# A change to a kernel

A Trainium2 kernel in raw Bass. Each change is traced through the code before it is run; then its result is given, and at the end why.

## The inputs

From the reference program:

~~~python
kernel_name = 'mk_xattn_ffn_d4_seqx_r4_f92e62'
~~~

The reference program's inputs, by name, type and shape:

~~~text
x: float32 [4, 1024, 256]
ctx_1024: float32 [4, 77, 256]
mask_1x1xSxS2_ik0: int32 [1, 1, 1024, 77]
L0_xattn_Wq: float32 [256, 256]
L0_xattn_bq: float32 [256]
L0_xattn_Wk: float32 [256, 256]
L0_xattn_bk: float32 [256]
L0_xattn_Wv: float32 [256, 256]
L0_xattn_bv: float32 [256]
L0_xattn_Wo: float32 [256, 256]
L0_xattn_bo: float32 [256]
L0_ffn_signatures_raw: float32 [64, 256]
L0_ffn_knot_values: float32 [8]
L0_ffn_temperature: float32 [1]
L0_ffn_compress_w1: float32 [256, 64]
L0_ffn_compress_b1: float32 [64]
L0_ffn_compress_w2: float32 [64, 2]
L0_ffn_compress_b2: float32 [2]
L0_ffn_spline_w1: float32 [64, 2, 16]
L0_ffn_spline_b1: float32 [64, 16]
L0_ffn_spline_w2: float32 [64, 16, 1]
L0_ffn_spline_b2: float32 [64, 1]
L0_ffn_directions: float32 [64, 256]
L0_ffn_norm_gamma: float32 [256]
L0_ffn_norm_beta: float32 [256]
L0_ffn_output_scale: float32 [1]
L1_xattn_Wq: float32 [256, 256]
L1_xattn_bq: float32 [256]
L1_xattn_Wk: float32 [256, 16]
L1_xattn_bk: float32 [16]
L1_xattn_Wv: float32 [256, 16]
L1_xattn_bv: float32 [16]
L1_xattn_Wo: float32 [256, 256]
L1_xattn_bo: float32 [256]
L1_ffn_router: float32 [256, 8]
L1_ffn_experts_gate: float32 [8, 256, 128]
L1_ffn_experts_up: float32 [8, 256, 128]
L1_ffn_experts_down: float32 [8, 128, 256]
L1_ffn_shared_gate: float32 [256, 256]
L1_ffn_shared_up: float32 [256, 256]
L1_ffn_shared_down: float32 [256, 256]
L2_xattn_w1_w: float32 [256, 256]
L2_xattn_w1_b: float32 [256]
L2_xattn_w2_w: float32 [256, 512]
L2_xattn_w2_b: float32 [256]
L2_ffn_group_centroids: float32 [8, 256]
L2_ffn_expert_centroids: float32 [32, 256]
L2_ffn_bias: float32 [32]
L2_ffn_wg: float32 [32, 256, 512]
L2_ffn_wu: float32 [32, 256, 512]
L2_ffn_wd: float32 [32, 512, 256]
L2_ffn_sg: float32 [256, 512]
L2_ffn_su: float32 [256, 512]
L2_ffn_sd: float32 [512, 256]
L3_xattn_w_out: float32 [256, 256]
L3_xattn_b_out: float32 [256]
L3_ffn_w1: float32 [1024, 256]
L3_ffn_conv_w: float32 [1024, 1, 3]
L3_ffn_conv_b: float32 [1024]
L3_ffn_w2: float32 [256, 1024]
~~~

## The kernel

This version passes the check below. Parts that the changes do not touch are left out, as marked.

~~~python
import concourse.bass as bass
from concourse import mybir
from contextlib import ExitStack
import numpy as np
f32 = mybir.dt.float32
bf16 = mybir.dt.bfloat16
i32 = mybir.dt.int32
u32 = mybir.dt.uint32
f32r = mybir.dt.float32r
ALU = mybir.AluOpType
ACT = mybir.ActivationFunctionType
AX = mybir.AxisListType.X
P = 128
B, S, D = 4, 1024, 256
KC = D // P
CTX, CTXP = 77, 80
# ... lines 17 to 21 left out
TOK = TT * P
# ... lines 23 to 26 left out
E2, G2, K2, HE = 32, 8, 4, 512
CAP = int(B * S / E2 * K2 * 1.25)
CT = CAP // P
# ... lines 30 to 34 left out
NPR = LAG + 1
UNITS = KC * TT
FFN2 = HE // P
# ... lines 38 to 47 left out
class Sems:
    def __init__(self, nc, ctx):
        self.nc, self.ctx, self.all = nc, ctx, []
    def one(self, name):
        s = self.ctx.enter_context(self.nc.semaphore(name))
        self.all.append(s.num)
        return s
    def pair(self, name):
        return [self.one(f"{name}{g}") for g in range(G)]
    def rezero(self):
        for n in sorted(self.all):
            if n - 1 not in self.all:
                m = n
                while m + 1 in self.all:
                    m += 1
                self.nc.gpsimd.sem_clear(range(n, m + 1))
        self.nc.all_engine_barrier()
# ... lines 65 to 68 left out
def build(nc, a, out):
    top = ExitStack()
    with top:
# ... lines 72 to 76 left out
        def sbt(name, shape, dt=f32, ctx=top):
            return ctx.enter_context(nc.sbuf_tensor(name, shape, dt))
        GP = [top.enter_context(nc.psum_tensor(f"GP{g}", [P, 1024], f32)) for g in range(G)]
        SC = [top.enter_context(nc.psum_tensor(f"SC{g}", [P, 1024], f32)) for g in range(G)]
        ident = sbt("ident", [P, P])
# ... lines 82 to 90 left out
        both = ExitStack()
        with both:
            late_in, zero_in = both.enter_context(nc.semaphore("late_in")), both.enter_context(nc.semaphore("zero_in"))
            W = shared_buffers(sbt, both)
# ... lines 95 to 148 left out
def three_products(nc, out, lhs, rhs, start, stop):
    for n, (l, r) in enumerate(((0, 0), (0, 1), (1, 0))):
        last = nc.tensor.matmul(out, lhs[l], rhs[r], start=start and n == 0, stop=stop and n == 2)
    return last
# ... lines 153 to 193 left out
def attention_dve(nc, dve, T, sm, n, link, SC):
    for slot in range(UNITS + 1):
        for g in range(G):
            u = slot
            if u < UNITS:
                src, pr = four_heads(SC[g][:, :]), heads(T[f"PR{u % NPR}"][g][:, :, :])
# ... lines 200 to 241 left out
SPLIT_WEIGHTS = (("wg1", KC, E1 * DE), ("wu1", KC, E1 * DE), ("wd1", E1 + KC, D), ("wsg1", KC, D), ("wsu1", KC, D),
# ... lines 243 to 256 left out
    w["before"] = sb("before", [P, P], bf16)
    w["onesb"] = sb("onesb", [P, P], bf16)
    return w
def attention_layers(W, late_in, zero_in, xmid, nc, a, sbt, GP, SC, ident, identb, onesf, headof, blockhead, eps, x1, buf, oute, slots, gates, out):
    ctx = ExitStack()
    with ctx:
# ... lines 263 to 267 left out
        router1, route2, iota32, count, ctxT, before, onesb = (W[n] for n in ("router1", "route2", "iota32", "count", "ctxT", "before", "onesb"))
# ... lines 269 to 296 left out
        HG = two("HG", [P, TOK])
# ... lines 298 to 311 left out
        with pre:
# ... lines 313 to 321 left out
            block = pre.enter_context(nc.Block())
# ... lines 323 to 345 left out
            def _(sp):
                for n, (dst, src) in enumerate(loads):
                    full = dst[:, :, :] if len(dst.shape) == 3 else dst[:, :]
                    sp.dma_start(full, src).then_inc(loaded, 16)
                for dst, src in parts:
                    sp.dma_start(dst, src).then_inc(loaded, 16)
                sp.wait_ge(zeroed, 1)
                first = [(ctxT[:, :, 0:CTX], ctxTv[0])] + [(Xin[g][:, :, :], xv[0, g]) for g in range(G)]
                for dst, src in first:
                    sp.dma_start(dst, src).then_inc(first_in, 16)
                for dst, src in late_loads(a, W):
                    sp.dma_start(dst, src).then_inc(late_in, 16)
                for e in range(NZERO):
                    sp.dma_start(buf[e * P * ZR * ZREP:(e + 1) * P * ZR * ZREP, :].rearrange("(p z r) n -> p z (r n)", p=P, r=ZR),
                                 bc_at(zeros[:, :], 1, ZREP))\
                        .then_inc(zero_in, 16)
                sp.wait_ge(first_in, 16 * len(first))
# ... lines 363 to 423 left out
            def _(act):
                act.wait_ge(loaded, 16 * nload)
                nc.scalar.activation(csq[:, :], cen[:, :], ACT.Square, accum_out=cn[:, :]).then_inc(cached, 1)
                act.wait_ge(cached, 1)
                nc.scalar.activation(cn[:, :], cn[:, :], ACT.Sqrt).then_inc(rooted, 1)
            @block.tensor
            def _(pe):
                pe.wait_ge(made, 1)
                pe.wait_ge(quant, 1)
                for k in range(KC):
                    last = nc.tensor.transpose(GP[0][:, k * NT:(k + 1) * NT], sgs[:, k * P:(k + 1) * P], ident[0:NT, 0:NT])
                last.then_inc(tr, 1)
                pe.wait_ge(norm, 1)
                n = G2 + E2
                for k in range(KC):
                    last = nc.tensor.transpose(GP[1][:, k * n:(k + 1) * n], cen[:, k * P:(k + 1) * P], ident[0:n, 0:n])
                last.then_inc(tr, 1)
        sm.rezero()
        with nc.Fori(0, B) as b:
            rnd = ExitStack()
# ... lines 444 to 454 left out
                    def _(sp):
                        nextb = (b + 1) % B
                        sp.wait_ge(kv_psum, 2)
                        sp.dma_start(ctxT[:, :, 0:CTX], ctxTv[bass.ds(nextb, 1)].squeeze(0)).then_inc(ctx_in, 16)
                        for g in range(G):
                            sp.wait_ge(sm["x_bias"][g], 1)
                            sp.wait_ge(sm["xn_ready"][g], 1)
                            sp.dma_start(Xin[g][:, :, :], xv[bass.ds(nextb, 1), g].squeeze(0)).then_inc(sm["x_in"][g], 16)
                        for g in range(G):
                            sp.wait_ge(sm["x_done"][g], 1)
                            sp.dma_start(xmidv[bass.ds(b, 1), g].squeeze(0), T["X"][g][:, :, :]).then_inc(sm["x_out"][g], 16)
                        sp.wait_ge(ctx_in, 16)
                        for g in range(G):
                            sp.wait_ge(sm["x_in"][g], 16)
                            sp.wait_ge(sm["x_out"][g], 16)
                    @block.gpsimd
                    def _(pool):
                        def add_row(g, row, ready, need):
                            pool.wait_ge(ready[g], need)
                            x = T["X"][g][:, :, :]
                            nc.gpsimd.tensor_tensor(x, x, bc_at(row[:, :], 1, TT), ALU.add).then_inc(sm["x_bias"][g], 1)
                        for g in range(G):
                            nc.gpsimd.tensor_tensor(T["X"][g][:, :, :], Xin[g][:, :, :], bc_at(bo0r[:, :], 1, TT), ALU.add).then_inc(sm["x_bias"][g], 1)
                        attention_pool(nc, pool, T, sm, 0)
                        for g in range(G):
                            add_row(g, betar, sm["xn_ready"], 2)
                        for g in range(G):
                            add_row(g, bo1r, sm["xn_ready"], 3)
                        attention_pool(nc, pool, T, sm, 1)
# ... lines 484 to 769 left out
def feed_forward_layers(W, late_in, zero_in, xmid, nc, a, sbt, GP, SC, ident, identb, onesf, headof, blockhead, eps, x1, buf, oute, slots, gates, out):
    ctx = ExitStack()
    with ctx:
# ... lines 773 to 782 left out
        high, low = ({n: sb(f"{n}_{part}", [P, k, c], f32r) for n, k, c in SPLIT_WEIGHTS} for part in ("hi", "lo"))
# ... lines 784 to 786 left out
        HG, HF = two("HG", [P, TOK]), two("HF", [P, TOK])
        Xin = two("Xin", [P, TT, D])
        ctxN = sb("ctxN", [CTXP, D])
        w1_2, w2_2, router1, route2, b1_2c, b2_2r, bias2r, iota32, count, ctxT, before, onesb = (
            W[n] for n in ("w1_2", "w2_2", "router1", "route2", "b1_2c", "b2_2r", "bias2r", "iota32", "count", "ctxT", "before", "onesb"))
# ... lines 792 to 808 left out
        with pre:
# ... lines 810 to 813 left out
            with nc.Block() as block:
                @block.sync
                def _(sp):
                    sp.dma_start(ctxT[:, :, 0:CTX], ctxTv[0]).then_inc(first_in, 16)
                    sp.dma_start(ctxN[0:CTX, :], a["ctx"][0]).then_inc(first_in, 16)
                    for g in range(G):
                        sp.dma_start(Xin[g][:, :, :], xmidv[0, g]).then_inc(first_in, 16)
                    sp.wait_ge(first_in, 16 * (2 + G))
                @block.scalar
                def _(act):
                    act.wait_ge(late_in, 16 * nlate)
                    for n, _, _ in SPLIT_WEIGHTS:
                        nc.scalar.activation(high[n][:, :, :], W[n], ACT.Copy).then_inc(split_high, 1)
                def low_halves(engine, eng, mine):
                    for i, (n, _, _) in enumerate(SPLIT_WEIGHTS):
                        if (n in by_pool) == mine:
                            engine.wait_ge(split_high, i + 1)
                            eng.tensor_tensor(low[n][:, :, :], W[n], high[n][:, :, :].bitcast(f32), ALU.subtract).then_inc(split_low, 1)
                @block.vector
                def _(dve):
                    for g in range(G):
                        nc.vector.memset(T["PR0"][g][:, :, :], 0.0)
                        nc.vector.memset(coef[g][:, :, :], 1.0)
                    low_halves(dve, nc.vector, False)
                @block.gpsimd
                def _(pool):
                    low_halves(pool, nc.gpsimd, True)
            sm.rezero()
        scattered = [ctx.enter_context(nc.semaphore(f"scattered{g}")) for g in range(G)]
        with nc.Fori(0, B) as b:
            rnd = ExitStack()
            with rnd:
# ... lines 846 to 851 left out
                vchain, achain, ctx_in, stored = (sm_all.one("f_" + n) for n in ("vchain", "achain", "ctx_in", "stored"))
                with nc.Block() as block:
                    @block.sync
                    def _(sp):
                        nextb = (b + 1) % B
                        for g in range(G):
                            sp.wait_ge(sm["x_copied"][g], 1)
                            sp.wait_ge(sm["xn_ready"][g], 1)
                            sp.dma_start(Xin[g][:, :, :], xmidv[bass.ds(nextb, 1), g].squeeze(0)).then_inc(sm["x_in"][g], 16)
                        for g in range(G):
                            sp.wait_ge(sm["ot_psum"][g], 1)
                        sp.dma_start(ctxT[:, :, 0:CTX], ctxTv[bass.ds(nextb, 1)].squeeze(0)).then_inc(ctx_in, 16)
                        sp.dma_start(ctxN[0:CTX, :], a["ctx"][bass.ds(nextb, 1)].squeeze(0)).then_inc(ctx_in, 16)
                        for g in range(G):
                            sp.wait_ge(sm["slots_ready"][g], 1)
                            sp.dma_start(slots[bass.ds(b * G + g, 1)].squeeze(0), slot_out[g][:, :, :].rearrange("p t k -> p (t k)")).then_inc(stored, 16)
                            sp.dma_start(gates[bass.ds(b * G + g, 1)].squeeze(0), gk[g][:, :, :].rearrange("p t k -> p (t k)")).then_inc(stored, 16)
                            sp.wait_ge(sm["dn_taken"][g], E1 + KC + FFN2)
                            sp.dma_start(x1v[bass.ds(b, 1), g].squeeze(0), T["X"][g][:, :, :]).then_inc(sm["x_out"][g], 16)
                        sp.wait_ge(ctx_in, 32)
                        sp.wait_ge(stored, 16 * 2 * G)
                        for g in range(G):
                            sp.wait_ge(sm["x_in"][g], 16)
                            sp.wait_ge(sm["x_out"][g], 16)
                    @block.gpsimd
                    def _(pool):
# ... lines 878 to 886 left out
                        def low_hidden(q):
                            for g in range(G):
                                hi, lo = Hs[g][q % 2]
                                pool.wait_ge(sm["h_high"][g], q + 1)
                                nc.gpsimd.tensor_tensor(lo[:, :], HF[g][:, :], hi[:, :].bitcast(f32), ALU.subtract).then_inc(sm["h_low"][g], 1)
# ... lines 892 to 915 left out
                    def _(act):
# ... lines 917 to 940 left out
                        def split_xt():
                            for g in range(G):
                                act.wait_ge(sm["xt_ready"][g], nxt[g])
                                nc.scalar.activation(XTs[g][0][:, :, :], T["XT"][g][:, :, :], ACT.Copy).then_inc(sm["xt_high"][g], 1)
                        def gated_steps(base, count, between=None):
                            for e in range(count):
                                q = base + e
                                for g in range(G):
                                    act.wait_ge(sm["gu_psum"][g], q + 1)
                                    if q:
                                        act.wait_ge(sm["h_mult"][g], q)
                                    nc.scalar.activation(HG[g][:, :], SC[g][:, 0:TOK], ACT.Silu).then_inc(sm["silu_ready"][g], 1)
                                if e == 0 and between is not None:
                                    between()
                                for g in range(G):
                                    act.wait_ge(sm["h_mult"][g], q + 1)
                                    if q >= 2:
                                        act.wait_ge(sm["dn_psum"][g], q - 1)
                                    nc.scalar.activation(Hs[g][q % 2][0][:, :], HF[g][:, :], ACT.Copy).then_inc(sm["h_high"][g], 1)
# ... lines 960 to 971 left out
                        for g in range(G):
                            act.wait_ge(sm["pt_psum"][g], 1)
                            nc.scalar.activation(T["PT"][g][:, :], GP[g][0:CTXP, 0:TOK], ACT.Copy).then_inc(sm["pt_ready"][g], 1)
                        for g in range(G):
                            act.wait_ge(sm["ot_psum"][g], 1)
                            nc.scalar.activation(T["OT"][g][:, :, :].rearrange("p k n -> p (k n)"), GP[g][:, :], ACT.Copy).then_inc(sm["ot_ready"][g], 1)
# ... lines 978 to 990 left out
                    def _(pe):
# ... lines 992 to 1017 left out
                        def gated(base, count, nsplit, between, gate_w, up_w, down_w):
                            def down(e):
                                q = base + e
                                for g in range(G):
                                    pe.wait_ge(sm["h_low"][g], q + 1)
                                    if q:
                                        pe.wait_ge(sm["dn_taken"][g], q)
                                    for t in range(TT):
                                        last = three_products(nc, GP[g][:, t * D:(t + 1) * D], [h[:, t * P:(t + 1) * P] for h in Hs[g][q % 2]],
                                                              [down_w(w, e) for w in WS], True, True)
                                    last.then_inc(sm["dn_psum"][g], 1)
                            for e in range(count):
                                q = base + e
                                for g in range(G):
                                    if e == 0:
                                        pe.wait_ge(sm["xt_low"][g], nsplit)
                                    if q:
                                        pe.wait_ge(sm["h_mult"][g], q)
# ... lines 1036 to 1039 left out
                                    last.then_inc(sm["gu_psum"][g], 1)
# ... lines 1041 to 1111 left out
                    @block.vector
                    def _(dve):
# ... lines 1114 to 1128 left out
                        def take_down(base, count, weight, low, between=None):
# ... lines 1130 to 1132 left out
                            def take(e):
                                for g in range(G):
                                    dve.wait_ge(sm["dn_psum"][g], base + e + 1)
# ... lines 1136 to 1138 left out
                                    last.then_inc(sm["dn_taken"][g], 1)
                                    dve.wait_ge(sm["dn_taken"][g], base + e + 1)
                            for e in range(count):
                                q = base + e
                                for g in range(G):
# ... lines 1144 to 1146 left out
                                    tt(HF[g][:, :], HG[g][:, :], SC[g][:, TOK:2 * TOK], ALU.mult).then_inc(sm["h_mult"][g], 1)
                                if low:
                                    for g in range(G):
                                        hi, lo = Hs[g][q % 2]
                                        dve.wait_ge(sm["h_high"][g], q + 1)
                                        tt(lo[:, :], HF[g][:, :], hi[:, :].bitcast(f32), ALU.subtract).then_inc(sm["h_low"][g], 1)
# ... lines 1153 to 1161 left out
                        for g in range(G):
# ... lines 1163 to 1166 left out
                            tt(prob[g][:, :, :], prob[g][:, :, :], bc_last(m1[g][:, :], E1), ALU.subtract).then_inc(sm["sub_ready"][g], 1)
# ... lines 1168 to 1186 left out
                        for g in range(G):
                            dve.wait_ge(sm["scores_ready"][g], 1)
                            src = SC[g][:, 0:TT * CTXP].rearrange("p (t k) -> p t k", k=CTXP)[:, :, 0:CTX]
                            link(nc.vector.reduce_max(T["mx"][g][:, 0:TT], src, AX))
                            tt(T["PR0"][g][:, 0:TT, 0:CTX], src, bc_last(T["mx"][g][:, 0:TT], CTX), ALU.subtract).then_inc(sm["shifted"][g], 1)
# ... lines 1192 to 1196 left out
                        for g in range(G):
# ... lines 1198 to 1201 left out
                            n = G2 + E2
# ... lines 1203 to 1219 left out
                            for t in range(TT):
                                e4 = rsc[g][:, t, G2:].rearrange("p (g e) -> p g e", g=G2)
                                last = tt(e4, e4, bc_last(gm[g][:, t, :], E2 // G2), ALU.mult)
                            link(last)
                            for t in range(TT):
                                e4 = rsc[g][:, t, G2:].rearrange("p (g e) -> p g e", g=G2)
                                last = tt(e4, e4, bc_last(gmb[g][:, t, :], E2 // G2), ALU.add)
# ... lines 1227 to 1234 left out
                            for t in range(TT):
                                last = tt(oh4[g][:, t, :, :], bc_at(iota32[:, :], 1, K2), bc_last(idxf[g][:, t, 0:K2], E2), ALU.is_equal)
# ... lines 1237 to 1239 left out
                            tt(gk[g][:, :, :], top8[g][:, :, 0:K2], bc_last(top8[g][:, :, 0], K2), ALU.subtract).then_inc(sm["g_sub"][g], 1)
                        def places():
                            for g in range(G):
                                dve.wait_ge(sm["pos_psum"][g], 1)
                                last = tt(Mf[g][:, :, :], GP[g][:, 0:TT * E2].rearrange("p (t e) -> p t e", e=E2), bc_at(count[:, :], 1, TT), ALU.add)
                                if g == G - 1:
                                    link(last)
                                    last = tt(count[:, :], count[:, :], GP[g][:, TT * E2:(TT + 1) * E2], ALU.add)
                                last.then_inc(sm["pos_taken"][g], 1)
                                dve.wait_ge(sm["pos_taken"][g], 1)
                            for g in range(G):
                                for t in range(TT):
                                    last = tt(ohp[g][:, t, :, :], oh4[g][:, t, :, :], bc_at(Mf[g][:, t, :], 1, K2), ALU.mult)
                                link(last)
                                link(nc.vector.reduce_sum(pos[g][:, :, :], ohp[g][:, :, :, :], AX))
                                link(tsc(keep[g][:, :, :], pos[g][:, :, :], float(CAP), None, ALU.is_lt))
                                base = slot[g][:, :, :]
                                link(tsc(base, idxf[g][:, :, 0:K2], float(CAP), None, ALU.mult))
                                link(tt(place[g][:, :, :], base, pos[g][:, :, :], ALU.add))
                                link(tsc(far[g][:, :, :], keep[g][:, :, :], -1e6, 1e6, ALU.mult, ALU.add))
                                link(tt(place[g][:, :, :], place[g][:, :, :], far[g][:, :, :], ALU.add))
                                nc.vector.tensor_copy(slot_in[g][:, :, :], place[g][:, :, :]).then_inc(sm["places_ready"][g], 1)
                                link(tsc(pos[g][:, :, :], pos[g][:, :, :], float(CAP - 1), None, ALU.min))
                                link(tt(base, base, pos[g][:, :, :], ALU.add))
                                link(nc.vector.tensor_copy(slot_out[g][:, :, :], base))
                                dve.wait_ge(sm["g_exp"][g], 1)
                                link(nc.vector.reduce_sum(m1[g][:, :], gk[g][:, :, :], AX))
                                link(nc.vector.reciprocal(m1[g][:, :], m1[g][:, :]))
                                link(tt(gk[g][:, :, :], gk[g][:, :, :], bc_last(m1[g][:, :], K2), ALU.mult))
# ... lines 1269 to 1275 stand in the diff
    ctx = ExitStack()
    with ctx:
        def two(name, shape, dt=f32):
            return [sbt(f"{name}_{i}", shape, dt, ctx) for i in range(2)]
# ... lines 1280 to 1286 stand in the diff
        rowsin, rowsout = two("rowsin", [P, CT, D]), two("rowsout", [P, CT, D])
        gate_w = [[w[:, 0, :].rearrange("p (k n) -> p k n", k=KC) for w in Wsp[i]] for i in range(2)]
        up_w = [[w[:, 1, :].rearrange("p (k n) -> p k n", k=KC) for w in Wsp[i]] for i in range(2)]
        down_w = [[w[:, 2, :].rearrange("p (h n) -> p h n", h=FFN2) for w in Wsp[i]] for i in range(2)]
        NU = FFN2 * NCH
# ... lines 1292 to 1457 stand in the diff
    EARLY = 0
    PH = 3
    BT = G * TT
    with ctx:
        def sb(name, shape, dt=f32):
            return sbt(name, shape, dt, ctx)
        def two(name, shape, dt=f32):
            return [sb(f"{name}_{g}", shape, dt) for g in range(G)]
        T = {}
        for name, shape in (("X", [P, TT, D]), ("XN", [P, TT, D]), ("XT", [P, KC, TOK]), ("OT", [P, KC, TOK]),
                            *((f"PR{i}", [P, HH, CTXP]) for i in range(NPR)), ("PT", [P, 2, BLK, P]), ("stats", [P, TT, 6]),
                            ("mv", [P, TT, 2]), ("sd", [P, TT]), ("rstd", [P, TT]), ("nw", [P, TT]), ("mx", [P, HH]),
                            *((f"rs{i}", [P, HH]) for i in range(NPR))):
            T[name] = two("L3" + name, shape)
        wo3, bo3r = sb("wo3", [P, KC, D]), sb("bo3r", [P, D])
        w1q, w2q = sb("w1q", [P, KC, DHID], f32r), sb("w2q", [P, NHC, D], bf16)
# ... lines 1474 to 1499 left out
        gathered = [ctx.enter_context(nc.semaphore(f"gathered{g}")) for g in range(G)]
# ... lines 1501 to 1517 left out
        def gather(g, t, picks):
            for k in picks:
                nc.gpsimd.indirect_dma_start(picked[g][:, t, k, :], None, oute[:, :],
                                             bass.IndirectOffsetOnAxis(ap=so[g][:, t, k:k + 1], axis=0)).then_inc(gathered[g], 16)
        pre = ExitStack()
        with pre:
            sm = Sems(nc, pre)
            loaded, summed, vchain, total, padded, slots_in, first_in, mask_in, ctx_in = (
                sm.one("p3_" + n) for n in ("loaded", "summed", "vchain", "total", "padded", "slots_in", "first_in", "mask_in", "ctx_in"))
            w1f = SL[:, 0:KC, :]
            w2f = SL[:, KC:KC + 2, :].rearrange("p a b -> p (a b)").rearrange("p (k d) -> p k d", d=D)
            part = sbt("part", [P, 2], ctx=pre)
            ws = sbt("ws", [P, 2], ctx=pre)
            with nc.Block() as block:
                @block.sync
                def _(sp):
# ... lines 1534 to 1537 left out
                    for dst, src in loads:
                        sp.dma_start(dst, src).then_inc(loaded, 16)
# ... lines 1540 to 1542 left out
                    ctx = [(ctxT[:, :, 0:CTX], ctxTv[0])]
                    ctx += [(ctxrows[p0:p0 + n, j, :], a["ctx"][0, c0:c0 + n, :]) for j, p0, c0, n in pieces]
                    for dst, src in ctx:
                        sp.dma_start(dst, src).then_inc(ctx_in, 16)
# ... lines 1547 to 1549 left out
                    for dst, src in first:
                        sp.dma_start(dst, src).then_inc(first_in, 16)
                    sp.wait_ge(first_in, 16 * len(first))
                @block.gpsimd
                def _(pool):
                    pool.wait_ge(slots_in, 16 * G)
                    for g in range(G):
                        for t in range(TT):
                            gather(g, t, range(K2))
                    for g in range(G):
                        pool.wait_ge(gathered[g], 16 * TT * K2)
                @block.vector
                def _(dve):
# ... lines 1563 to 1577 left out
                    for i, wm in enumerate((wm1, wm2)):
                        link(nc.vector.tensor_scalar(wm[:, :], GP[0][:, i:i + 1], 1.0 / (D * DHID), 1e-5, ALU.mult, ALU.max))
                        link(nc.vector.reciprocal(ws[:, i:i + 1], wm[:, :]))
                    for i, (w, q) in enumerate(((w1f, w1q[:, :, :]), (w2f, w2q[:, :, :]))):
                        link(nc.vector.tensor_scalar(w, w, ws[:, i:i + 1], MAGIC, ALU.mult, ALU.add))
                        link(nc.vector.tensor_scalar(w, w, MAGIC, -1.0, ALU.subtract, ALU.max))
# ... lines 1584 to 1592 left out
                @block.tensor
                def _(pe):
                    pe.wait_ge(summed, 1)
                    nc.tensor.matmul(GP[0][:, 0:2], onesf[:, :], part[:, :], start=True, stop=True).then_inc(total, 1)
            sm.rezero()
        with nc.Fori(0, B) as b:
            rnd = ExitStack()
            with rnd:
                sa = Sems(nc, rnd)
                sm = {n: sa.pair("l3_" + n) for n in ATTENTION_SEMS + (
                    "x_in", "x_out", "gates_in", "slots_in", "var_ready", "sd_ready", "xn_ready", "xt_psum", "xt_ready", "y_psum", "x_bias",
                    "xq_ready", "xq_high", "xq_low", "h_psum", "z0_ready", "z_ready", "s_ready",
                    "am_ready", "amt_psum", "s2_psum", "o_psum", "o_ready")}
                vchain, pchain, ctx_in, s2_ready, amx, pooled, rounded, q_ready = (
                    sa.one("l3_" + n) for n in ("vchain", "pchain", "ctx_in", "s2_ready", "amx", "pooled", "rounded", "q_ready"))
                with nc.Block() as block:
                    @block.sync
                    def _(sp):
                        nextb = (b + 1) % B
                        sp.dma_start(ctxT[:, :, 0:CTX], ctxTv[bass.ds(nextb, 1)].squeeze(0)).then_inc(ctx_in, 16)
                        for j, p0, c0, n in pieces:
                            sp.dma_start(ctxrows[p0:p0 + n, j, :], a["ctx"][bass.ds(nextb, 1), c0:c0 + n, :].squeeze(0)).then_inc(ctx_in, 16)
                        for g in range(G):
                            sp.dma_start(so[g][:, :, :].rearrange("p t k -> p (t k)"), slotv[bass.ds(nextb, 1), g].squeeze(0)).then_inc(sm["slots_in"][g], 16)
                        for g in range(G):
                            sp.dma_start(gk3[g][:, :, :].rearrange("p t k -> p (t k)"), gatev[bass.ds(nextb, 1), g].squeeze(0)).then_inc(sm["gates_in"][g], 16)
                        for g in range(G):
                            sp.wait_ge(sm["x_bias"][g], 1)
                            sp.wait_ge(sm["xn_ready"][g], 1)
                            sp.dma_start(Xin[g][:, :, :], x1v[bass.ds(nextb, 1), g].squeeze(0)).then_inc(sm["x_in"][g], 16)
                        for g in range(G):
                            sp.wait_ge(sm["o_ready"][g], 1)
                            sp.dma_start(ov[bass.ds(b, 1), g].squeeze(0), T["X"][g][:, :, :]).then_inc(sm["x_out"][g], 16)
                        for g in range(G):
                            sp.wait_ge(sm["x_out"][g], 16)
                    @block.gpsimd
                    def _(pool):
# ... lines 1630 to 1642 left out
                        def combine(g):
                            pool.wait_ge(sm["x_in"][g], 16)
# ... lines 1645 to 1656 left out
                    def _(act):
# ... lines 1658 to 1662 left out
                        for g in range(G):
                            act.wait_ge(sm["xt_psum"][g], 1)
                            nc.scalar.activation(T["XT"][g][:, :, :].rearrange("p k n -> p (k n)"), GP[g][:, :], ACT.Copy).then_inc(sm["xt_ready"][g], 1)
# ... lines 1666 to 1668 left out
                        for g in range(G):
                            act.wait_ge(sm["xt_psum"][g], 2)
                            nc.scalar.activation(XQ[g][0][:, :, :].rearrange("p k n -> p (k n)"), GP[g][:, :], ACT.Copy).then_inc(sm["xq_high"][g], 1)
                        for h in range(NHC):
                            z = Z[h % 2]
                            act.wait_ge(sm["h_psum"][h % 2], h // 2 + 1)
                            if h >= 2:
                                act.wait_ge(sm["s_ready"][h % 2], h // 2)
                            nc.scalar.activation(z[:, :], SC[h % 2][:, :], ACT.Identity, bias=cbc[:, h:h + 1], scale=cwc[:, h, 1:2]).then_inc(sm["z0_ready"][h % 2], 1)
                            if h:
                                p = h - 1
                                act.wait_ge(sm["z_ready"][p % 2], p // 2 + 1)
                                nc.scalar.activation(SL[:, p, :], Z[p % 2][:, :], ACT.Silu).then_inc(sm["s_ready"][p % 2], 1)
                        p = NHC - 1
                        act.wait_ge(sm["z_ready"][p % 2], p // 2 + 1)
                        nc.scalar.activation(SL[:, p, :], Z[p % 2][:, :], ACT.Silu).then_inc(sm["s_ready"][p % 2], 1)
                        for g in range(G):
                            act.wait_ge(sm["s2_psum"][g], 1)
                            nc.scalar.activation(S2B[:, g * TOK:(g + 1) * TOK], GP[g][:, 0:TOK], ACT.Copy).then_inc(s2_ready, 1)
# ... lines 1688 to 1693 left out
                    def _(pe):
# ... lines 1695 to 1700 left out
                        attention_pe(nc, pe, T, sm, 0, T["XT"], lambda g: pe.wait_ge(sm["xt_ready"][g], 1), Kbd, Vbd, SC, GP, ident,
# ... lines 1702 to 1743 left out
                    def _(dve):
# ... lines 1745 to 1773 left out
                        for g in range(G):
                            dve.wait_ge(sm["xq_high"][g], 1)
                            hi, lo = (v[:, :, :].rearrange("p k n -> p (k n)") for v in XQ[g])
                            tt(lo, GP[g][:, :], hi.bitcast(f32), ALU.subtract).then_inc(sm["xq_low"][g], 1)
# ... lines 1778 to 1782 left out
                        for i in range(2):
                            dve.wait_ge(sm["s_ready"][i], NHC // 2)
# ... lines 1785 to 1852 left out
~~~

## The check

Each version is built for the chip and then run in the instruction-level simulator with its race detector on. The run must end, and the outputs must be finite and agree with the reference within bounds. A version can fail by a data race, a semaphore race, a deadlock, NaN or inf, wrong values, a read of memory that it has not written, or a refusal by the build. The simulator fills memory that was never written with NaN and refuses most reads of bytes that still belong to an earlier tile.

## Change 1, to the kernel above

~~~diff
--- before.py
+++ after.py
@@ -1269,7 +1269,6 @@
                                 tt(gk[g][:, :, :], gk[g][:, :, :], keep[g][:, :, :], ALU.mult).then_inc(sm["slots_ready"][g], 1)
                         take_down(E1 + KC, FFN2, lambda g, t, e: 1.0, True, places)
                 sm_all.rezero()
-EU = 16
 NCH = 2
 CC = CAP // NCH
 def experts(nc, a, sbt, GP, SC, ident, identb, onesf, headof, blockhead, eps, x1, buf, oute, slots, gates, out):
@@ -1280,7 +1279,6 @@
         NW = 3
         Wraw = two("Wraw", [P, NW, KC * HE])
         Wsp = [[sbt(f"W{part}_{i}", [P, NW, KC * HE], f32r, ctx) for part in ("hi", "lo")] for i in range(2)]
-        XE = sbt("XE", [P, KC, CAP], f32, ctx)
         Xsp = [[sbt(f"X{part}_{i}", [P, KC, CAP], f32r, ctx) for part in ("hi", "lo")] for i in range(2)]
         Hsp = [[sbt(f"H{part}_{i}", [P, FFN2, CAP], f32r, ctx) for part in ("hi", "lo")] for i in range(2)]
         SG, HF = two("SG", [P, CC]), two("HF", [P, CC])
@@ -1292,166 +1290,163 @@
         DOWN_AT, ROWS_AT = 1, 3
         rowsv = buf.rearrange("(e t p) d -> e p t d", p=P, t=CT)
         outv = oute.rearrange("(e t p) d -> e p t d", p=P, t=CT)
-        with nc.Fori(0, E2 // EU) as r:
-            rnd = ExitStack()
-            with rnd:
-                sa = Sems(nc, rnd)
-                t_psum, t_ready, gu_psum, s_ready, h_mult, h_made, dn_psum, dn_taken, w_high, w_split, x_high, x_split, x_low, h_high = (
-                    sa.one("e_" + n) for n in ("t_psum", "t_ready", "gu_psum", "s_ready", "h_mult", "h_made", "dn_psum", "dn_taken",
-                                               "w_high", "w_split", "x_high", "x_split", "x_low", "h_high"))
-                w_in, x_in, stored = sa.pair("e_w_in"), sa.pair("e_x_in"), sa.pair("e_stored")
-                with nc.Block() as block:
-                    @block.sync
-                    def _(sp):
-                        def load(j):
-                            e, i = r * EU + j, j % 2
-                            if j >= 2:
-                                sp.wait_ge(t_psum, j - 1)
-                            sp.dma_start(rowsin[i][:, :, :], rowsv[bass.ds(e, 1)].squeeze(0)).then_inc(x_in[i], 16)
-                            if j >= 2:
-                                sp.wait_ge(w_split, j - 1)
-                            for n, w in enumerate((a["L2_wg"], a["L2_wu"], a["L2_wd"])):
-                                k = FFN2 if n == 2 else KC
-                                sp.dma_start(Wraw[i][:, n, :].rearrange("p (k n) -> p k n", k=k),
-                                             w.rearrange("e (k p) n -> e p k n", p=P)[bass.ds(e, 1)].squeeze(0)).then_inc(w_in[i], 16)
-                        load(0)
-                        for j in range(EU):
-                            if j + 1 < EU:
-                                load(j + 1)
-                            if j:
-                                sp.wait_ge(dn_taken, j)
-                                sp.dma_start(outv[bass.ds(r * EU + j - 1, 1)].squeeze(0), rowsout[(j - 1) % 2][:, :, :]).then_inc(stored[(j - 1) % 2], 16)
-                        sp.wait_ge(dn_taken, EU)
-                        sp.dma_start(outv[bass.ds(r * EU + EU - 1, 1)].squeeze(0), rowsout[(EU - 1) % 2][:, :, :]).then_inc(stored[(EU - 1) % 2], 16)
-                        for i in range(2):
-                            sp.wait_ge(stored[i], 16 * (EU // 2))
-                    @block.tensor
-                    def _(pe):
-                        def transpose_rows(j):
-                            pe.wait_ge(x_in[j % 2], 16 * (j // 2 + 1))
-                            if j >= 2:
-                                pe.wait_ge(dn_taken, j - 1)
-                            for k in range(KC):
-                                for t in range(CT):
-                                    last = nc.tensor.transpose(GP[k][:, t * P:(t + 1) * P], rowsin[j % 2][:, t, k * P:(k + 1) * P], ident[:, :])
-                            last.then_inc(t_psum, 1)
-                        def down(j):
-                            i = j % 2
-                            pe.wait_ge(h_made, (j + 1) * NU)
-                            pe.wait_ge(t_ready, min(j + 2, EU))
+        rnd = ExitStack()
+        with rnd:
+            sa = Sems(nc, rnd)
+            t_psum, x_high, x_low, gu_psum, s_ready, h_mult, h_high, h_made, dn_psum, dn_taken, w_high, w_split = (
+                sa.one("e_" + n) for n in ("t_psum", "x_high", "x_low", "gu_psum", "s_ready", "h_mult", "h_high", "h_made", "dn_psum",
+                                           "dn_taken", "w_high", "w_split"))
+            w_in, x_in, stored = sa.pair("e_w_in"), sa.pair("e_x_in"), sa.pair("e_stored")
+            with nc.Block() as block:
+                @block.sync
+                def _(sp):
+                    def load(j):
+                        i = j % 2
+                        if j >= 2:
+                            sp.wait_ge(t_psum, j - 1)
+                        sp.dma_start(rowsin[i][:, :, :], rowsv[j]).then_inc(x_in[i], 16)
+                        if j >= 2:
+                            sp.wait_ge(w_split, NW * (j - 1))
+                        for n, w in enumerate((a["L2_wg"], a["L2_wu"], a["L2_wd"])):
+                            k = FFN2 if n == 2 else KC
+                            sp.dma_start(Wraw[i][:, n, :].rearrange("p (k n) -> p k n", k=k),
+                                         w.rearrange("e (k p) n -> e p k n", p=P)[j]).then_inc(w_in[i], 16)
+                    load(0)
+                    for j in range(E2):
+                        if j + 1 < E2:
+                            load(j + 1)
+                        if j:
+                            sp.wait_ge(dn_taken, j)
+                            sp.dma_start(outv[j - 1], rowsout[(j - 1) % 2][:, :, :]).then_inc(stored[(j - 1) % 2], 16)
+                    sp.wait_ge(dn_taken, E2)
+                    sp.dma_start(outv[E2 - 1], rowsout[(E2 - 1) % 2][:, :, :]).then_inc(stored[(E2 - 1) % 2], 16)
+                    for i in range(2):
+                        sp.wait_ge(stored[i], 16 * (E2 // 2))
+                @block.tensor
+                def _(pe):
+                    def transpose_rows(j):
+                        pe.wait_ge(x_in[j % 2], 16 * (j // 2 + 1))
+                        if j >= 2:
+                            pe.wait_ge(dn_taken, j - 1)
+                        for k in range(KC):
                             for t in range(CT):
-                                o = (GP[0] if t < 4 else GP[1])[:, (t % 4) * D:(t % 4 + 1) * D]
-                                for h in range(FFN2):
-                                    last = three_products(nc, o, [v[:, h, t * P:(t + 1) * P] for v in Hsp[i]], [w[:, h, :] for w in down_w[i]],
-                                                          h == 0, h == FFN2 - 1)
-                            last.then_inc(dn_psum, 1)
-                        transpose_rows(0)
-                        for j in range(EU):
-                            i = j % 2
-                            pe.wait_ge(w_split, j + 1)
-                            pe.wait_ge(x_split, j + 1)
-                            pe.wait_ge(x_low, j + 1)
-                            for u in range(NU):
-                                h, n = u // NCH, u % NCH
-                                q = j * NU + u
-                                if q >= 2:
-                                    pe.wait_ge(h_mult, q - 1)
-                                for o, W in ((0, gate_w[i]), (512, up_w[i])):
-                                    for k in range(KC):
-                                        last = three_products(nc, SC[u % 2][:, o:o + CC], [w[:, k, h * P:(h + 1) * P] for w in W],
-                                                              [x[:, k, n * CC:(n + 1) * CC] for x in Xsp[i]], k == 0, k == KC - 1)
-                                last.then_inc(gu_psum, 1)
-                                if u == DOWN_AT and j:
-                                    down(j - 1)
-                                if u == ROWS_AT and j + 1 < EU:
-                                    transpose_rows(j + 1)
-                        down(EU - 1)
-                    @block.scalar
-                    def _(act):
-                        def take_rows(j):
+                                last = nc.tensor.transpose(GP[k][:, t * P:(t + 1) * P], rowsin[j % 2][:, t, k * P:(k + 1) * P], ident[:, :])
+                        last.then_inc(t_psum, 1)
+                    def down(j):
+                        i = j % 2
+                        pe.wait_ge(h_made, (j + 1) * NU)
+                        pe.wait_ge(x_low, min(j + 2, E2) * KC * NCH)
+                        for t in range(CT):
+                            o = (GP[0] if t < 4 else GP[1])[:, (t % 4) * D:(t % 4 + 1) * D]
+                            for h in range(FFN2):
+                                last = three_products(nc, o, [v[:, h, t * P:(t + 1) * P] for v in Hsp[i]], [w[:, h, :] for w in down_w[i]],
+                                                      h == 0, h == FFN2 - 1)
+                        last.then_inc(dn_psum, 1)
+                    transpose_rows(0)
+                    for j in range(E2):
+                        i = j % 2
+                        pe.wait_ge(w_split, NW * j + 2)
+                        pe.wait_ge(x_low, KC * NCH * (j + 1))
+                        for u in range(NU):
+                            h, n = u // NCH, u % NCH
+                            q = j * NU + u
+                            if q >= 2:
+                                pe.wait_ge(h_mult, q - 1)
+                            for o, W in ((0, gate_w[i]), (512, up_w[i])):
+                                for k in range(KC):
+                                    last = three_products(nc, SC[u % 2][:, o:o + CC], [w[:, k, h * P:(h + 1) * P] for w in W],
+                                                          [x[:, k, n * CC:(n + 1) * CC] for x in Xsp[i]], k == 0, k == KC - 1)
+                            last.then_inc(gu_psum, 1)
+                            if u == DOWN_AT and j:
+                                down(j - 1)
+                            if u == ROWS_AT and j + 1 < E2:
+                                transpose_rows(j + 1)
+                    pe.wait_ge(w_split, NW * E2)
+                    down(E2 - 1)
+                @block.scalar
+                def _(act):
+                    def weights_high(j, n):
+                        if n == 0:
+                            act.wait_ge(w_in[j % 2], 16 * NW * (j // 2 + 1))
+                        if n == 2 and j >= 2:
+                            act.wait_ge(dn_psum, j - 1)
+                        nc.scalar.activation(Wsp[j % 2][0][:, n, :], Wraw[j % 2][:, n, :], ACT.Copy).then_inc(w_high, 1)
+                    def rows_high(j, k, n):
+                        if k == 0 and n == 0:
                             act.wait_ge(t_psum, j + 1)
-                            if j:
-                                act.wait_ge(x_split, j)
-                                act.wait_ge(x_low, j)
-                            for k in range(KC):
-                                last = nc.scalar.activation(XE[:, k, :], GP[k][:, 0:CAP], ACT.Copy)
-                            last.then_inc(t_ready, 1)
-                        take_rows(0)
-                        for j in range(EU):
-                            for u in range(NU):
-                                q = j * NU + u
-                                act.wait_ge(gu_psum, q + 1)
-                                if q >= 2:
-                                    act.wait_ge(h_mult, q - 1)
-                                nc.scalar.activation(SG[u % 2][:, :], SC[u % 2][:, 0:CC], ACT.Silu).then_inc(s_ready, 1)
-                                if u == ROWS_AT and j + 1 < EU:
-                                    take_rows(j + 1)
-                    @block.gpsimd
-                    def _(pool):
-                        for j in range(EU):
-                            i = j % 2
-                            for n in range(NW):
-                                pool.wait_ge(w_high, NW * j + n + 1)
-                                last = nc.gpsimd.tensor_tensor(Wsp[i][1][:, n, :], Wraw[i][:, n, :], Wsp[i][0][:, n, :].bitcast(f32), ALU.subtract)
-                            last.then_inc(w_split, 1)
-                            pool.wait_ge(x_high, 2 * j + 1)
-                            nc.gpsimd.tensor_tensor(Xsp[i][1][:, 0, :], XE[:, 0, :], Xsp[i][0][:, 0, :].bitcast(f32), ALU.subtract).then_inc(x_split, 1)
-                    @block.vector
-                    def _(dve):
-                        def high(dst, src):
-                            return nc.vector.tensor_copy(dst, src)
-                        def weights_high(j, n):
-                            if n == 0:
-                                dve.wait_ge(w_in[j % 2], 16 * NW * (j // 2 + 1))
-                            high(Wsp[j % 2][0][:, n, :], Wraw[j % 2][:, n, :]).then_inc(w_high, 1)
-                        def rows_high(j):
-                            dve.wait_ge(t_ready, j + 1)
-                            for k in range(KC):
-                                high(Xsp[j % 2][0][:, k, :], XE[:, k, :]).then_inc(x_high, 1)
-                        def rows_low(j):
-                            dve.wait_ge(x_high, 2 * j + 2)
-                            nc.vector.tensor_tensor(Xsp[j % 2][1][:, 1, :], XE[:, 1, :], Xsp[j % 2][0][:, 1, :].bitcast(f32), ALU.subtract).then_inc(x_low, 1)
-                        def take_output(j):
-                            dve.wait_ge(dn_psum, j + 1)
-                            if j >= 2:
-                                dve.wait_ge(stored[j % 2], 16 * (j // 2))
-                            nc.vector.tensor_copy(rowsout[j % 2][:, 0:4, :].rearrange("p t d -> p (t d)"), GP[0][:, :])
-                            nc.vector.tensor_copy(rowsout[j % 2][:, 4, :], GP[1][:, 0:D]).then_inc(dn_taken, 1)
-                        rows_high(0)
-                        rows_low(0)
-                        for n in range(NW):
-                            weights_high(0, n)
-                        def halves(q):
-                            h, n = q % NU // NCH, q % NCH
-                            return (v[:, h, n * CC:(n + 1) * CC] for v in Hsp[q // NU % 2])
-                        def hidden_low(q):
-                            hi_, lo_ = halves(q)
-                            dve.wait_ge(h_high, q + 1)
-                            nc.vector.tensor_tensor(lo_, HF[q % 2][:, :], hi_.bitcast(f32), ALU.subtract).then_inc(h_made, 1)
-                        for j in range(EU):
-                            for u in range(NU):
-                                q = j * NU + u
-                                dve.wait_ge(s_ready, q + 1)
-                                if q >= 2:
-                                    dve.wait_ge(h_made, q - 1)
-                                nc.vector.tensor_tensor(HF[u % 2][:, :], SG[u % 2][:, :], SC[u % 2][:, 512:512 + CC], ALU.mult).then_inc(h_mult, 1)
-                                if q:
-                                    hidden_low(q - 1)
-                                dve.wait_ge(h_mult, q + 1)
-                                hi_, _ = halves(q)
-                                high(hi_, HF[u % 2][:, :]).then_inc(h_high, 1)
-                                if u == DOWN_AT and j:
+                        nc.scalar.activation(Xsp[j % 2][0][:, k, n * CC:(n + 1) * CC], GP[k][:, n * CC:(n + 1) * CC], ACT.Copy)\
+                            .then_inc(x_high, 1)
+                    def hidden_high(q):
+                        h, n = q % NU // NCH, q % NCH
+                        act.wait_ge(h_mult, q + 1)
+                        if q >= 2 * NU and q % NU == 0:
+                            act.wait_ge(dn_psum, q // NU - 1)
+                        nc.scalar.activation(Hsp[q // NU % 2][0][:, h, n * CC:(n + 1) * CC], HF[q % 2][:, :], ACT.Copy).then_inc(h_high, 1)
+                    for k in range(KC):
+                        for n in range(NCH):
+                            rows_high(0, k, n)
+                    for n in range(NW):
+                        weights_high(0, n)
+                    for j in range(E2):
+                        for u in range(NU):
+                            q = j * NU + u
+                            act.wait_ge(gu_psum, q + 1)
+                            if q >= 2:
+                                act.wait_ge(h_mult, q - 1)
+                            nc.scalar.activation(SG[u % 2][:, :], SC[u % 2][:, 0:CC], ACT.Silu).then_inc(s_ready, 1)
+                            if j + 1 < E2 and u >= NU - KC * NCH:
+                                v = u - (NU - KC * NCH)
+                                rows_high(j + 1, v // NCH, v % NCH)
+                            hidden_high(q)
+                            if u == DOWN_AT and j + 1 < E2:
+                                for n in range(NW):
+                                    weights_high(j + 1, n)
+                @block.vector
+                def _(dve):
+                    def weights_low(j, n):
+                        dve.wait_ge(w_high, NW * j + n + 1)
+                        nc.vector.tensor_tensor(Wsp[j % 2][1][:, n, :], Wraw[j % 2][:, n, :], Wsp[j % 2][0][:, n, :].bitcast(f32), ALU.subtract)\
+                            .then_inc(w_split, 1)
+                    def rows_low(j, k, n):
+                        s = slice(n * CC, (n + 1) * CC)
+                        dve.wait_ge(x_high, KC * NCH * j + k * NCH + n + 1)
+                        nc.vector.tensor_tensor(Xsp[j % 2][1][:, k, s], GP[k][:, s], Xsp[j % 2][0][:, k, s].bitcast(f32), ALU.subtract)\
+                            .then_inc(x_low, 1)
+                    def take_output(j):
+                        dve.wait_ge(dn_psum, j + 1)
+                        if j >= 2:
+                            dve.wait_ge(stored[j % 2], 16 * (j // 2))
+                        nc.vector.tensor_copy(rowsout[j % 2][:, 0:4, :].rearrange("p t d -> p (t d)"), GP[0][:, :])
+                        nc.vector.tensor_copy(rowsout[j % 2][:, 4, :], GP[1][:, 0:D]).then_inc(dn_taken, 1)
+                    def hidden_low(q):
+                        h, n = q % NU // NCH, q % NCH
+                        hi_, lo_ = (v[:, h, n * CC:(n + 1) * CC] for v in Hsp[q // NU % 2])
+                        dve.wait_ge(h_high, q + 1)
+                        nc.vector.tensor_tensor(lo_, HF[q % 2][:, :], hi_.bitcast(f32), ALU.subtract).then_inc(h_made, 1)
+                    for k in range(KC):
+                        for n in range(NCH):
+                            rows_low(0, k, n)
+                    for n in range(NW):
+                        weights_low(0, n)
+                    for j in range(E2):
+                        for u in range(NU):
+                            q = j * NU + u
+                            dve.wait_ge(s_ready, q + 1)
+                            if q >= 2:
+                                dve.wait_ge(h_made, q - 1)
+                            nc.vector.tensor_tensor(HF[u % 2][:, :], SG[u % 2][:, :], SC[u % 2][:, 512:512 + CC], ALU.mult).then_inc(h_mult, 1)
+                            if j + 1 < E2 and u >= NU - KC * NCH:
+                                v = u - (NU - KC * NCH)
+                                rows_low(j + 1, v // NCH, v % NCH)
+                            hidden_low(q)
+                            if u == DOWN_AT:
+                                if j + 1 < E2:
+                                    for n in range(NW):
+                                        weights_low(j + 1, n)
+                                if j:
                                     take_output(j - 1)
-                                if j + 1 < EU:
-                                    if u in (2, 3, 4):
-                                        weights_high(j + 1, u - 2)
-                                    if u == ROWS_AT + 1:
-                                        rows_high(j + 1)
-                                    if u == ROWS_AT + 2:
-                                        rows_low(j + 1)
-                        hidden_low(EU * NU - 1)
-                        take_output(EU - 1)
-                sa.rezero()
+                    take_output(E2 - 1)
+            sa.rezero()
 def layer_3(nc, a, sbt, GP, SC, ident, identb, onesf, headof, blockhead, eps, x1, buf, oute, slots, gates, out):
     ctx = ExitStack()
     NHC = DHID // P
~~~

### Trace

1. The hunks in order.
 - `EU = 16` goes.
 - `XE` (`[P, KC, CAP]` f32, SBUF) goes.
 - The expert phase loses its `nc.Fori` over `E2 // EU`. The 32 experts are unrolled, with one `Sems` set.
 - Semaphores `t_ready`, `x_split` go. `x_high`, `x_low`, `w_split`, `h_high` change counts.
 - Sync: `rowsv[j]`, `outv[j]` and the weight sources use Python indices; the `w_split` wait becomes `NW * (j - 1)`.
 - Tensor: waits become `NW * j + 2`, `KC * NCH * (j + 1)`, and `min(j + 2, E2) * KC * NCH` in `down`.
 - Scalar now makes all high parts (W, X, H); the rows come straight from `GP[k]`, in chunks of `CC`.
 - Pool has no block. Vector makes all low parts, with rows again read from `GP[k]`.

2. Constants. CAP = 4096/32*4*1.25 = 640, CT = 5, CC = 320, KC = 2, FFN2 = 4, NU = 8, KC*NCH = 4, NW = 3. `GP[k]` is 1024 f32, two 2 KiB banks: columns 0-511 and 512-1023. Chunk n=0 (0-319) lies in the first bank; chunk n=1 (320-639) lies in both.

3. Sync: can `load(j)` overwrite unread data? For j=2, `t_psum` >= 1 means rows 0 have been transposed; `w_split` >= 3 means all three low parts of expert 0 exist, each made after its high part. For j=31, the counts are 30 and 90. `Wraw` and `rowsin` are safe. The three DMAs of `w_in[i]` are waited only as 48*(j//2+1), and load j follows consumption of load j-2, so no partial sum can be met by another load. Final `stored[i]` = 16*16 = 256, equal to the sum of 16 stores. Closed.

4. Tensor and weights: gate and up of expert j need `w_split` 3j+2, which Vector reaches in the order n=0,1,2. `down(j-1)` runs at u=1 of expert j, after the wait for 3j+2, so the down weights (3j) are complete. The last one has `pe.wait_ge(w_split, NW * E2)` = 96. Closed.

5. Overwriting `Wsp`: expert j+1 is written at u=1 of expert j, into the buffers of j-1. Scalar has by then waited `gu_psum` >= 8j+2, past all of j-1's gate/up matmuls. For n=2 it waits `dn_psum` >= j, which is `down(j-1)`. Vector's low part waits for `w_high`, so it inherits these. Is there a cycle at that wait? `down(j-1)` needs `h_made` 8j and `x_low` 4(j+1); both come from Vector in expert j-1. PE reaches it after unit 8j+1, which waits for `h_mult` 8j. No cycle.

6. Hidden buffers: unit q writes `HF[q % 2]` after `h_made` >= q-1, meaning `hidden_low(q-2)` has ended, which itself followed `h_high`. `SG` waits for `h_mult` q-1, and so does `SC`. `Hsp` at q=16 waits `dn_psum` >= 1, so `down(0)` has ended. `hidden_low(q)` reads `HF` after `h_high` q+1, which Scalar makes only after `h_mult` q+1, so the same-engine read-after-write is covered by a semaphore. Closed.

7. `GP` between PE and the readers. Expert 0: transposes, then PE waits for `x_low` 4, so all four Scalar reads and four Vector reads are over. At u=3 it writes rows 1. At u=1 of expert 1, `down(0)` waits for `x_low` 8. `take_output(0)` gives `dn_taken` 1, and `transpose_rows(2)` waits for 1. Expert 31: there is no transpose after `down(30)`; `down(31)` waits for `h_made` 256, made by Vector after `take_output(30)` in its queue, which the Trainium skill's PSUM page calls strict FIFO for that engine. This closes PE against the others.

8. Rows per unit: u=4..7 of expert j give v=0..3, that is (k,n) = (0,0),(0,1),(1,0),(1,1). `rows_high` waits `t_psum` j+2; PE transposes after u=3 and before u=4, so it is reached. `Xsp[(j+1)%2]` was last read by expert j-1's matmuls, ended by `gu_psum`. `x_high` numbers 4j+2k+n+1 match the Scalar order. Closed for bytes and counts.

9. Operand legality: the Scalar Copy into f32r is a form already used on `XTs`. Vector's subtract has one PSUM tensor input, `GP[k][:, s]`, and one SBUF input, within the limit of one PSUM input. No Pool instruction touches PSUM. SBUF use shrinks.

10. Do Scalar and Vector meet in one bank of `GP[k]`? In the prologue Scalar issues `rows_high(0, 0, 0)`, `(0, 0, 1)`, `(0, 1, 0)`, `(0, 1, 1)` with only one wait, at k=0,n=0. Vector issues `rows_low(0, 0, 0)` after `dve.wait_ge(x_high, 1)`. That value arrives when Scalar's first chunk ends. Scalar then reads `GP[0][:, 320:640]`, of which 320-511 lie in the first bank, while Vector reads `GP[0][:, 0:320]` in the same bank, on all four quadrants.

11. Does any line separate these two? Scalar does not wait for `x_low` anywhere. The next Scalar wait is `w_in`, after all four chunks. So nothing orders chunk (0,1) on Scalar against the low part of chunk (0,0) on Vector. The same pair repeats for `GP[1]`. The Trainium skill's PSUM page says that two engines on one bank and quadrant at once raise a collision, reads against reads and disjoint columns included, and that the readers get wrong data.

12. Did the old code have this pair? Old `take_rows` was the only reader of the transposed rows in `GP`, and both later readers used `XE` in SBUF. In the gate/up units, Scalar reads `SC` columns 0-319 and Vector 512-831, in different banks. Layer 3's `xq_high` copies all of `GP[g]` before Vector subtracts, so Scalar has moved on to the other tensor. The new half-row chunks remove that separation.

13. In the steady state the meeting is only possible: after `rows_high(j+1,0,0)` Scalar runs `hidden_high` and the next Silu before chunk (0,1), giving Vector time. No wait by Scalar on `x_low` enforces it. The prologue suffices: the wait releases Vector just as Scalar goes on to the same bank.

14. Weighing. Waits, buffer reuse and counts close; no deadlock appears, and no unwritten read. The one fault is the unordered Scalar and Vector reads of one PSUM bank in the first expert's row split, met before any matmul of the phase. It is not a byte overlap between a write and a read, so the remaining chance of a pass lies in a checker that ignores read against read. The forecast is a PSUM bank conflict.

Verdict before the run: it fails with a data race (chance of passing: 40 in 100).

### Result

The version failed with a data race.

~~~text
PsumBankConflict: PSUM bank conflict (core 0): DVE READ(GP0) and the earlier Activation READ(GP0) both use PSUM bank 0, partitions 0-31, and nothing orders them: the earlier instruction is Activation instruction #912 and engine DVE is only synchronized with Activation instructions through #911.
Prior Instruction I-10459 : ACT Activation out=[dt.float32r@Xhi_0_set+320:[[1280, 128], [1, 320]]] in=[dt.float32@GP0_set+320:[[1024, 128], [1, 320]], 0, 1, 0] func=ActivationFunctionType.Copy  update:S[e_x_high]++1
Current Instruction I-12086 : DVE TensorTensor wait:S[e_x_high]>=1 out=[dt.float32r@Xlo_0_set:[[1280, 128], [1, 320]]] in=[dt.float32@GP0_set:[[1024, 128], [1, 320]], dt.float32@Xhi_0_set:[[1280, 128], [1, 320]]] op=AluOpType.subtract  update:S[e_x_low]++1
~~~

## Trying a fix

Step 10 found this fault, and step 11 the missing order: the message's `GP0_set+320` read is `rows_high(0, 0, 1)`, instruction #912, whereas `S[e_x_high]>=1` orders `rows_low(0, 0, 0)` only after #911. Vector's wait must cover both chunks of `GP[k]`, in every expert and for both `k`.

~~~diff
--- before.py
+++ after.py
@@ -1410,5 +1410,5 @@
                     def rows_low(j, k, n):
                         s = slice(n * CC, (n + 1) * CC)
-                        dve.wait_ge(x_high, KC * NCH * j + k * NCH + n + 1)
+                        dve.wait_ge(x_high, KC * NCH * j + (k + 1) * NCH)
                         nc.vector.tensor_tensor(Xsp[j % 2][1][:, k, s], GP[k][:, s], Xsp[j % 2][0][:, k, s].bitcast(f32), ALU.subtract)\
                             .then_inc(x_low, 1)
~~~

Vector now waits for 4j+2 on `GP[0]` and 4j+4 on `GP[1]`, so Scalar has left that tensor. Scalar's next rows there follow `t_psum`, hence PE's wait on `x_low`. The new risk is a cycle at u=4 or u=6, where Vector waits for Scalar's next unit. That unit needs only `h_mult` counts already given, so none closes. A pass is likely, unless the first conflict hid another fault in the unrolled phase. Chance of passing: 88 in 100.

The patched version passed the check.

The run confirms that raising the wait in `rows_low` removes the conflict and adds no deadlock; it was not run on a chip. The patch cures the fault for both tensors and every expert. It gives up the overlap of Vector's first low part with Scalar's second chunk. The forecast's "needs only `h_mult` counts already given" is false: that unit also waits `gu_psum`, which PE supplies without those rows.

## Why change 1 failed

The rule that decides is in the Trainium skill's PSUM page: two engines on one bank and quadrant collide, reads against reads and disjoint columns included. It reports error 1004 and wrong data for colliding readers, so on a chip the results could be wrong when the reads overlap in time. Before the change, Scalar alone read the transposed rows in PSUM, and Vector and Pool read `XE` in SBUF.

The trace in hindsight. Steps 10 and 11 decided it, and both hold. Step 1 is false on one point: `h_high` does not change counts, since before and after it rises by 1 per unit and is waited at `q + 1`; only its producer moves from Vector to Scalar. The forecast does not rest on that point.

Step 14's doubt, whether the checker ignores read against read, is settled: the message lists READ against READ. The failing run stopped in the prologue, so it did not show the steady-state meeting of step 13. Step 14 names only the first expert's row split, but by the code the same pair is unordered in the later experts too. The patched version orders that pair too, and it ran to the end.

To carry over. When PSUM reads by two engines are cut into column chunks, map each chunk onto the 512-column f32 banks, and check that the first engine's later chunks do not share a bank with the chunk just released to the second engine, unless a wait orders the two reads.
